# A change to a kernel

A Trainium2 kernel in raw Bass. Each change is traced through the code before it is run; then its result is given, and at the end why.

## The inputs

From the reference program:

~~~python
kernel_name = 'mk_prb_d1_jaxref_r8_7be27f'
_drawn_inputs = setup_inputs
def setup_inputs(seed: int=0):
    np.random.seed(seed)
    _w = jnp.asarray
    def _L0_attn_setup():
        import jax, jax.numpy as jnp
        import numpy as np
        N, L, D_IN, H, HD, D_OUT = (4, 256, 128, 16, 64, 128)
        DIM = H * HD
        key = jax.random.key(seed)
        ks = jax.random.split(key, 5)
        s_in = 1.0 / np.sqrt(D_IN)
        s_d = 1.0 / np.sqrt(DIM)
        return {'data': jax.random.normal(ks[0], (N, L, D_IN), jnp.float32), 'W_qkv': jax.random.uniform(ks[1], (D_IN, 3 * DIM), jnp.float32, -s_in, s_in), 'b_qkv': jax.random.uniform(ks[2], (3 * DIM,), jnp.float32, -s_in, s_in), 'W_out': jax.random.uniform(ks[3], (DIM, D_OUT), jnp.float32, -s_d, s_d), 'b_out': jax.random.uniform(ks[4], (D_OUT,), jnp.float32, -s_d, s_d)}
    _L0_attn_in = _L0_attn_setup()
    def _L0_ffn_setup():
        import jax, jax.numpy as jnp
        import numpy as np
        from jax import lax
        T, B, I, M, O = (32, 64, 128, 128, 128)
        def _xavier(key, shape):
            fan_out, fan_in = shape
            limit = float(np.sqrt(6.0 / (fan_in + fan_out)))
            return jax.random.uniform(key, shape, jnp.float32, -limit, limit)
        key = jax.random.key(seed)
        ks = jax.random.split(key, 9)
        x = jax.random.normal(ks[0], (T, B, I), jnp.float32)
        return {'x': x, 'wf': _xavier(ks[1], (M, I)), 'uf': _xavier(ks[2], (M, M)), 'bf': jnp.zeros((M,), jnp.float32), 'wi': _xavier(ks[3], (M, I)), 'ui': _xavier(ks[4], (M, M)), 'bi': jnp.zeros((M,), jnp.float32), 'wc': _xavier(ks[5], (M, I)), 'uc': _xavier(ks[6], (M, M)), 'bc': jnp.zeros((M,), jnp.float32), 'wo': _xavier(ks[7], (O, I)), 'uo': _xavier(ks[8], (O, M)), 'bo': jnp.zeros((O,), jnp.float32), 'in_c': jnp.zeros((M,), jnp.float32)}
    _L0_ffn_in = _L0_ffn_setup()
    _d = {'L0_attn_data': _L0_attn_in['data'], 'L0_attn_W_qkv': _L0_attn_in['W_qkv'], 'L0_attn_b_qkv': _L0_attn_in['b_qkv'], 'L0_attn_W_out': _L0_attn_in['W_out'], 'L0_attn_b_out': _L0_attn_in['b_out'], 'L0_ffn_wf': _L0_ffn_in['wf'], 'L0_ffn_uf': _L0_ffn_in['uf'], 'L0_ffn_bf': _L0_ffn_in['bf'], 'L0_ffn_wi': _L0_ffn_in['wi'], 'L0_ffn_ui': _L0_ffn_in['ui'], 'L0_ffn_bi': _L0_ffn_in['bi'], 'L0_ffn_wc': _L0_ffn_in['wc'], 'L0_ffn_uc': _L0_ffn_in['uc'], 'L0_ffn_bc': _L0_ffn_in['bc'], 'L0_ffn_wo': _L0_ffn_in['wo'], 'L0_ffn_uo': _L0_ffn_in['uo'], 'L0_ffn_bo': _L0_ffn_in['bo'], 'L0_ffn_in_c': _L0_ffn_in['in_c']}
    _x0 = _d['L0_attn_data']
    _d['L0_attn_data'] = jax.random.normal(jax.random.fold_in(jax.random.key(seed), 1), (8, 512, 128), dtype=_x0.dtype)
    del _x0
    return _d
def setup_inputs(seed=0):
    import zlib
    import numpy as np
    out = dict(_drawn_inputs(seed))
    spreads = {'L0_ffn_bf': (0.0, 0.736),
     'L0_ffn_bi': (0.0, 0.698),
     'L0_ffn_bc': (0.0, 0.1),
     'L0_ffn_bo': (0.0, 0.1),
     'L0_ffn_in_c': (0.0, 0.8)}
    factors = {'L0_attn_W_qkv': 3.775, 'L0_attn_b_out': 3.666}
    for name, (base, spread) in spreads.items():
        noise = np.random.default_rng([zlib.crc32(name.encode()), seed]).standard_normal(out[name].shape)
        drawn = base * np.exp(spread * noise) if base else spread * noise
        out[name] = jnp.asarray(drawn.astype(out[name].dtype))
    for name, factor in factors.items():
        out[name] = (out[name] * factor).astype(out[name].dtype)
    return out
~~~

## The kernel

This version passes the check below. Parts that the changes do not touch are left out, as marked.

~~~python
import concourse.bass as bass
from concourse import mybir
from contextlib import ExitStack
def build_block(nc, data, W_qkv, b_qkv, W_out, b_out, wf, uf, bf, wi, ui, bi, wc, uc, bc, wo, uo, bo, in_c, out):
    f32 = mybir.dt.float32
    f32r = mybir.dt.float32r
    ALU = mybir.AluOpType
    ACT = mybir.ActivationFunctionType
    AX = mybir.AxisListType
    P = 128
    N, L, D = data.shape
    DIM = W_qkv.shape[1] // 3
    PAIRS = DIM // P
    HD = P // 2
    TB = L // P
    SCALE = float(HD) ** -0.5
    EPS = 1e-5
    HALVES = 2
    BIASES = 3 * PAIRS + 6
    B_V, B_OUT, B_F, B_I, B_C, B_O, IN_C = 2 * PAIRS, 3 * PAIRS, 25, 26, 27, 28, 29
    OWN = [slice(0, HD), slice(HD, P)]
    AUX = [slice(0, 1), slice(HD, HD + 1)]
    W_PARTS = (2, 0, 1)
# ... lines 24 to 27 left out
    with ctx:
        def sb(name, shape, dt=f32):
            return ctx.enter_context(nc.sbuf_tensor(name, shape, dt))
        def sem(name):
            return ctx.enter_context(nc.semaphore(name))
# ... lines 33 to 38 left out
        XH = sb("XH", [P, N, L], f32r)
        XL = sb("XL", [P, N, L], f32r)
        WH = sb("WH", [P, 3 * DIM], f32r)
        WL = sb("WL", [P, 3 * DIM], f32r)
        WO = sb("WO", [P, PAIRS, D])
        VALL = sb("VALL", [P, TB, DIM])
        XSH = sb("XSH", [P, L], f32r)
        XSL = sb("XSL", [P, L], f32r)
        QH = sb("QH", [P, 4, L], f32r)
        QL = sb("QL", [P, 4, L], f32r)
        KH = sb("KH", [P, 4, L], f32r)
        KL = sb("KL", [P, 4, L], f32r)
        MROW = sb("MROW", [P, 2, L], f32r)
        ONEROW = sb("ONEROW", [P, P], f32r)
        PSUMK = sb("PSUMK", [P, 2, L])
        R16 = sb("R16", [P, L // 32])
        RD = sb("RD", [P, L])
        AT = sb("AT", [P, PAIRS, L])
        OT = sb("OT", [P, L])
        TI = sb("TI", [P, L])
        TG = sb("TG", [P, L])
        RES = sb("RES", [P, TB, D])
        gwH = sb("gwH", [P, 8, P], f32r)
        gwL = sb("gwL", [P, 8, P], f32r)
        DH = sb("DH", [P, L], f32r)
        DL = sb("DL", [P, L], f32r)
        NM = sb("NM", [P, 2 * TB])
        TM = sb("TM", [2 * TB, P])
        epst = sb("epst", [P, 1])
        x_all = probs[:, 1, :, :, :].rearrange("p a b l -> p (a b l)").rearrange("p (n b d) -> p n b d", n=N, d=D)
        rest = probs[:, 0, :, :, :].rearrange("p a b l -> p (a b l)")
        W_raw = rest[:, 0:3 * DIM]
        w_raw = rest[:, 3 * DIM:3 * DIM + 8 * P].rearrange("p (w i) -> p w i", w=8)
        xn = [AT[:, a, :].rearrange("p (b d) -> p b d", d=D) for a in (0, 1, 5, 6)]
        brow = AT[0:32, 2, 0:P]
        stats = AT[:, 3, 0:6 * N * TB].rearrange("p (n b c) -> p n b c", b=TB, c=6)
        mv = AT[:, 4, 0:2 * N * TB].rearrange("p (n b c) -> p n b c", b=TB, c=2)
        std = AT[:, 4, 2 * P:2 * P + N * TB].rearrange("p (n b) -> p n b", b=TB)
        rstd = AT[:, 4, 3 * P:3 * P + N * TB].rearrange("p (n b) -> p n b", b=TB)
        state, tf, ti, tg = OT[:, :], RES[:, :, :].rearrange("p b d -> p (b d)"), TI[:, :], TG[:, :]
        st = ctx.enter_context(nc.psum_tensor("st", [P, 2, 2, L], f32))
        mx = ctx.enter_context(nc.psum_tensor("mx", [P, 2, L], f32))
        pv = ctx.enter_context(nc.psum_tensor("pv", [P, L], f32))
        misc = ctx.enter_context(nc.psum_tensor("misc", [P, L], f32))
        first_v = [st[:, tb // 2, tb % 2, :] for tb in range(TB)]
        first_q, first_k = [pv[:, :], st[:, 0, 0, :], mx[:, 0, :]], [misc[:, :], st[:, 0, 1, :], mx[:, 1, :]]
        q_bank, k_bank = st[:, 0, 0, :], pv[:, :]
        GATES = (1, 2, 0)
        gate_banks = [st[:, 0, 1, :], st[:, 1, 0, :], mx[:, 1, :]]
        x_banks = [mx[:, 0, :], mx[:, 1, :]] + [st[:, 1, 0, :], st[:, 1, 1, :], pv[:, :], misc[:, :]] * 2
        w_banks = [st[:, 0, 1, :], st[:, 0, 0, :]]
        passed_sp = sem("passed_sp")
        ld_x0 = sem("ld_x0")
        ld_b, ld_x, ld_w, ld_wo = sem("ld_b"), sem("ld_x"), sem("ld_w"), sem("ld_wo")
        ld_W = [sem("ld_Wq"), sem("ld_Wk"), sem("ld_Wv")]
        id0, id1, ones_set, pads_set, eps_set = sem("id0"), sem("id1"), sem("ones_set"), sem("pads_set"), sem("eps_set")
        bias_tr, bias_col, bias_half, bias_fold, bias_fin = (sem("bias_tr"), sem("bias_col"), sem("bias_half"),
                                                             sem("bias_fold"), sem("bias_fin"))
        gw_tr, gw_hi, gw_lo = sem("gw_tr"), sem("gw_hi"), sem("gw_lo")
        bn_part, bn_done, std_done, rstd_done, xn_done, xt_done, xh_done, xl_done = (
            sem("bn_part"), sem("bn_done"), sem("std_done"), sem("rstd_done"), sem("xn_done"), sem("xt_done"),
            sem("xh_done"), sem("xl_done"))
        wh_done, wl_done = sem("wh_done"), sem("wl_done")
        state_done, state_hi, state_lo, gate_done, t_done, ab_done, h_done, ht_done = (
            sem("state_done"), sem("state_hi"), sem("state_lo"), sem("gate_done"), sem("t_done"), sem("ab_done"),
            sem("h_done"), sem("ht_done"))
        q_done, k_done, v_done, den_done, o_done, tr_done = (
            sem("q_done"), sem("k_done"), sem("v_done"), sem("den_done"), sem("o_done"), sem("tr_done"))
        st_done, mx_done, pv_done = sem("st_done"), sem("mx_done"), sem("pv_done")
        v_evac, q_hi, k_hi, exp_done, pv_evac, o_evac = (
            sem("v_evac"), sem("q_hi"), sem("k_hi"), sem("exp_done"),
            sem("pv_evac"), sem("o_evac"))
        q_lo, k_lo, red_done, max_turned, tm_done, den_used, r16_done, rd_done, out_done = (
# ... lines 112 to 115 left out
        d_xs, d_res, out_rows = sem("d_xs"), sem("d_res"), sem("out_rows")
        def wait(eng, s, value):
            if not (isinstance(value, int) and value <= 0):
                eng.wait_ge(s, value)
        def placed(n, s):
            return (4 * n + s // 2 + 1) * 32
        def batches(eng, step):
            step(0, True, False)
            with eng.Fori(1, N - 1) as n:
                step(n, False, False)
            step(N - 1, False, True)
        block = ctx.enter_context(nc.Block())
        @block.sync
        def _(sp):
# ... lines 130 to 140 left out
            def stage_x(n):
                sp.wait_ge(xl_done, 1 if isinstance(n, int) and n == 0 else N)
                sp.dma_start(XSH[:, :].bitcast(f32), XH[:, n, :].bitcast(f32)).then_inc(d_xs, 16)
                sp.dma_start(XSL[:, :].bitcast(f32), XL[:, n, :].bitcast(f32)).then_inc(d_xs, 16)
            def place_max(n, s):
                t = 8 * n + s
                sp.wait_ge(tm_done, t + 1)
                sp.sem_inc(passed_sp, 1)
                for h in range(2):
                    sp.dma_start(MROW[AUX[h], s % 2, :].bitcast(f32).rearrange("p (b j) -> p b j", j=P),
                                 TM[TB * h:TB * h + TB, :]).then_inc(d_m[s % 2], 16)
            stage_x(0)
            sp.wait_ge(pads_set, 4)
            place_max(0, 0)
            def step(n, first, last):
                for s in range(PAIRS):
                    if s == 0 and not first:
                        sp.wait_ge(state_lo, N + 1)
                        sp.dma_start(RES[:, :, :], data_t[:, n - 1, :, :]).then_inc(d_res, 16)
                    if s == 3 and not first:
                        sp.wait_ge(out_done, n)
                        sp.sem_inc(passed_sp, 1)
                        sp.dma_start(out_t[:, n - 1, :, :], RES[:, :, :]).then_inc(out_rows, 16)
                    if s == 7 and not first:
                        sp.wait_ge(out_rows, 16 * n)
                        sp.sem_inc(passed_sp, 1)
                    if not (last and s == 7):
                        place_max(n, s + 1)
                    if s == 4 and not last:
                        sp.wait_ge(v_done, 8 * n + 8)
                        sp.sem_inc(passed_sp, 1)
                        stage_x(n + 1)
# ... lines 173 to 178 left out
        def _(pool):
# ... lines 180 to 191 left out
            def lo_weights(order):
                i = W_PARTS[order]
                pool.wait_ge(wh_done, order + 1)
                nc.gpsimd.tensor_tensor(WL[:, i * DIM:(i + 1) * DIM], W_raw[:, i * DIM:(i + 1) * DIM],
                                        WH[:, i * DIM:(i + 1) * DIM], ALU.subtract).then_inc(wl_done, 1)
            for order in range(3):
                lo_weights(order)
            def normalise(t, s):
                pool.wait_ge(rd_done, t + 1)
                pool.wait_ge(pv_evac, t + 1)
                nc.gpsimd.tensor_tensor(AT[:, s % PAIRS, :], AT[:, s % PAIRS, :], RD[:, :], ALU.mult).then_inc(norm_done, 1)
            def first_sum(t, s):
                pool.wait_ge(exp_done, 4 * t + 2)
                wait(pool, den_done, t)
                e = probs[:, s % 2, :, :, :]
                nc.gpsimd.tensor_tensor(PSUMK[:, :, :], e[:, :, 0, :], e[:, :, 1, :], ALU.add).then_inc(sum_part, 1)
            def second_sum(t, s):
                pool.wait_ge(exp_done, 4 * t + 3)
                pool.wait_ge(sum_part, 2 * t + 1)
                nc.gpsimd.tensor_tensor(PSUMK[:, :, :], PSUMK[:, :, :], probs[:, s % 2, :, 2, :], ALU.add).then_inc(sum_part, 1)
            def third_sum(t, s):
                pool.wait_ge(exp_done, 4 * t + 4)
                pool.wait_ge(sum_part, 2 * t + 2)
                nc.gpsimd.tensor_tensor(PSUMK[:, :, :], PSUMK[:, :, :], probs[:, s % 2, :, 3, :], ALU.add).then_inc(sum_done, 1)
            def step(n, first, last):
                for s in range(PAIRS):
                    t = 8 * n + s
                    if not (first and s < 1):
                        first_sum(t - 1, s - 1)
                        second_sum(t - 1, s - 1)
                    if not (first and s < 2):
                        normalise(t - 2, s - 2)
                    if not (first and s < 1):
                        third_sum(t - 1, s - 1)
# ... lines 226 to 229 left out
        def _(act):
            act.wait_ge(bias_tr, 1)
            nc.scalar.copy(bcol[:, 0:BIASES], misc[:, 0:BIASES]).then_inc(bias_col, 1)
            def deviation(n0, n1):
                act.wait_ge(bn_done, TB * n1)
                act.wait_ge(eps_set, 1)
                nc.scalar.activation(std[:, n0:n1, :], mv[:, n0:n1, :, 1], ACT.Sqrt, bias=epst[:, :]).then_inc(std_done, 1)
            def hi_x(n):
                act.wait_ge(xt_done, n + 1)
                nc.scalar.copy(XH[:, n, :], x_banks[n]).then_inc(xh_done, 1)
            def hi_weights(order):
                i = W_PARTS[order]
                act.wait_ge(ld_W[i], 16)
                nc.scalar.copy(WH[:, i * DIM:(i + 1) * DIM], W_raw[:, i * DIM:(i + 1) * DIM]).then_inc(wh_done, 1)
            def tanh_gate(s, k):
                g = GATES[k]
                act.wait_ge(gate_done, 3 * s + k + 1)
                nc.scalar.activation((tf, ti, tg)[g], gate_banks[k], ACT.Tanh,
                                     bias=bcol[:, B_C:B_C + 1] if g == 2 else bhalf[:, g:g + 1],
                                     scale=1.0 if g == 2 else 0.5).then_inc(t_done, 1)
            def hi_state(step):
                act.wait_ge(state_done, step + 1)
                nc.scalar.copy(DH[:, :], state).then_inc(state_hi, 1)
            def tanh_h(n):
                act.wait_ge(h_done, n + 1)
                nc.scalar.activation(OT[:, :], mx[:, 1, :], ACT.Tanh, bias=bcol[:, B_O:B_O + 1]).then_inc(ht_done, 1)
            def hi_q(t, s, source=q_bank):
                act.wait_ge(q_done, t + 1)
                wait(act, st_done, 4 * t - 12)
                nc.scalar.activation(QH[:, s % 4, :], source, ACT.Identity,
                                     bias=bcol[:, s % PAIRS:s % PAIRS + 1]).then_inc(q_hi, 1)
            def hi_k(t, s, source=k_bank):
                act.wait_ge(k_done, t + 1)
                wait(act, st_done, 4 * t - 12)
                nc.scalar.activation(KH[:, s % 4, :], source, ACT.Identity,
                                     bias=bcol[:, PAIRS + s % PAIRS:PAIRS + s % PAIRS + 1]).then_inc(k_hi, 1)
            def evac_v(group, half, tb, source=misc):
                act.wait_ge(v_done, group + 1)
                nc.scalar.copy(VALL[:, tb, half * L:(half + 1) * L], source[:, :]).then_inc(v_evac, 1)
            def evac_pv(n, t, s):
                act.wait_ge(pv_done, t + 1)
                if s == 0:
                    wait(act, o_done, n)
                nc.scalar.copy(AT[:, s % PAIRS, :], pv[:, :]).then_inc(pv_evac, 1)
            def exps(t, s, u):
                act.wait_ge(st_done, 4 * t + u + 1)
                wait(act, pv_done, t - 1)
                if u == 3:
                    wait(act, sum_done, t - 1)
                else:
                    wait(act, sum_part, 2 * t - 2 - (1 if u < 2 else 0))
                nc.scalar.activation(probs[:, s % 2, :, u, :], st[:, u % 2, :, :], ACT.Exp,
                                     scale=SCALE).then_inc(exp_done, 1)
# ... lines 283 to 294 left out
            for n in range(2, N):
                hi_x(n)
                if n >= 6:
                    k = n - 6
                    act.wait_ge(gw_tr, k + 1)
                    nc.scalar.mul(gwH[:, 4 * k:4 * k + 4, :], w_banks[k].rearrange("p (w m) -> p w m", m=P),
                                  0.5 if k else 1.0).then_inc(gw_hi, 1)
            act.wait_ge(bias_half, 1)
            act.wait_ge(wl_done, 3)
            act.wait_ge(gw_tr, 2)
            act.wait_ge(xn_done, TB * N)
            def step(n, first, last):
                for s in range(PAIRS):
                    t = 8 * n + s
                    if not (first and s < 2):
                        evac_pv(n - int(s < 2), t - 2, (s - 2) % PAIRS)
                    exps(t, s, 0)
                    if first:
                        hi_state(s)
                    exps(t, s, 1)
                    if not (last and s >= 5):
                        hi_q(t + 3, s + 3)
                        hi_k(t + 3, s + 3)
                    if 1 <= s < 5:
                        evac_v(3 + t, 1, s - 1)
                    elif not (first and s == 0) and not (last and s >= 5):
                        evac_v(3 + t, 0, (s - 5) % PAIRS)
                    if first:
                        for k in range(3):
                            tanh_gate(s, k)
                    if s == 0 and not first:
                        tanh_h(n - 1)
                    if last and s == 7:
                        tanh_h(N - 1)
                    exps(t, s, 2)
                    exps(t, s, 3)
                if first:
                    hi_state(N)
            batches(act, step)
            evac_pv(N - 1, 8 * N - 2, 6)
            evac_pv(N - 1, 8 * N - 1, 7)
        @block.vector
        def _(dve):
            nc.vector.memset(epst[:, :], EPS).then_inc(eps_set, 1)
            def moments(m):
                for k in range(2):
                    n = 2 * m + k
                    for b in range(TB):
                        nc.vector.bn_stats(stats[:, n, b, :], x_all[:, n, b, :]).then_inc(bn_part, 1)
                for k in range(2):
                    n = 2 * m + k
                    for b in range(TB):
                        dve.wait_ge(bn_part, TB * n + b + 1)
                        nc.vector.bn_aggr(mv[:, n, b, :], stats[:, n, b, :]).then_inc(bn_done, 1)
            def inverse_deviation(count, n0, n1):
                dve.wait_ge(std_done, count)
                nc.vector.reciprocal(rstd[:, n0:n1, :], std[:, n0:n1, :]).then_inc(rstd_done, 1)
            def standardise(n):
                dve.wait_ge(rstd_done, 1 if n < 2 else 2)
                wait(dve, xt_done, n - 3)
                for b in range(TB):
                    nc.vector.tensor_scalar(xn[n % 4][:, b, :], x_all[:, n, b, :], mv[:, n, b, 0:1], rstd[:, n, b:b + 1],
                                            ALU.subtract, ALU.mult).then_inc(xn_done, 1)
            def lo_x(n):
                dve.wait_ge(xh_done, n + 1)
                nc.vector.tensor_tensor(XL[:, n, :], x_banks[n], XH[:, n, :], ALU.subtract).then_inc(xl_done, 1)
            def lo_state(step):
                dve.wait_ge(state_hi, step + 1)
                nc.vector.tensor_tensor(DL[:, :], state, DH[:, :], ALU.subtract).then_inc(state_lo, 1)
            def keep(s):
                dve.wait_ge(t_done, 3 * s + 3)
                nc.vector.scalar_tensor_tensor(tf, tf, 1.0, state, ALU.add, ALU.mult).then_inc(ab_done, 1)
            def update(s):
                dve.wait_ge(t_done, 3 * s + 3)
                nc.vector.scalar_tensor_tensor(ti, ti, 1.0, tg, ALU.add, ALU.mult).then_inc(ab_done, 1)
                dve.wait_ge(ab_done, 2 * s + 2)
                nc.vector.scalar_tensor_tensor(state, tf, 0.5, ti, ALU.mult, ALU.add).then_inc(state_done, 1)
            def lo_k(t, s, source=k_bank):
                dve.wait_ge(k_hi, t + 1)
                nc.vector.scalar_tensor_tensor(KL[:, s % 4, :], source,
                                               bcol[:, PAIRS + s % PAIRS:PAIRS + s % PAIRS + 1],
                                               KH[:, s % 4, :], ALU.add, ALU.subtract).then_inc(k_lo, 1)
            def lo_q(t, s, source=q_bank):
                dve.wait_ge(q_hi, t + 1)
                nc.vector.scalar_tensor_tensor(QL[:, s % 4, :], source, bcol[:, s % PAIRS:s % PAIRS + 1],
                                               QH[:, s % 4, :], ALU.add, ALU.subtract).then_inc(q_lo, 1)
            def maxima(t, j):
                if j == 0:
                    wait(dve, max_turned, t)
                dve.wait_ge(mx_done, 4 * t + j + 1)
                nc.vector.tensor_reduce(NM[:, :].rearrange("p (h b) -> p h b", h=2)[:, :, j], mx[:, :, :], AX.X, ALU.max,
                                        negate=True).then_inc(red_done, 1)
            def take_max(n, t, s):
                dve.wait_ge(max_turned, t + 1)
                wait(dve, d_m[(s - 1) % 2], placed(n, s - 1))
                nc.vector.tensor_copy(TM[:, :], mx[0:2 * TB, 0, 0:P]).then_inc(tm_done, 1)
            def divisors(t, source=misc):
                dve.wait_ge(den_done, t + 1)
                wait(dve, norm_done, t)
                nc.vector.transpose(RD[:, :], source[:, :]).then_inc(den_used, 1)
                dve.wait_ge(den_used, t + 1)
                nc.vector.reciprocal(R16[:, :], RD[:, :].rearrange("p (c j) -> p c j", j=32)[:, :, 0]).then_inc(r16_done, 1)
                dve.wait_ge(r16_done, t + 1)
                nc.vector.transpose(RD[:, :].rearrange("p (c j) -> p c j", j=32),
                                    R16[:, :].unsqueeze(2).to_broadcast([P, L // 32, 32])).then_inc(rd_done, 1)
            def join(n, last=False):
                dve.wait_ge(o_done, n + 1)
                dve.wait_ge(ht_done, n + 1)
                nc.vector.scalar_tensor_tensor(OT[:, :], (mx[:, 0, :] if last else mx[:, 1, :]), bfin[:, :], OT[:, :], ALU.add,
                                               ALU.add).then_inc(o_evac, 1)
            def finish(n):
                dve.wait_ge(tr_done, n + 1)
                dve.wait_ge(d_res, 16 * n + 16)
                nc.vector.tensor_tensor(RES[:, :, :], mx[:, 1, :].rearrange("p (b d) -> p b d", d=D), RES[:, :, :],
                                        ALU.add).then_inc(out_done, 1)
            def lo_gates(k):
                dve.wait_ge(gw_hi, k + 1)
                nc.vector.scalar_tensor_tensor(gwL[:, 4 * k:4 * k + 4, :],
                                               w_banks[k].rearrange("p (w m) -> p w m", m=P), 0.5 if k else 1.0,
                                               gwH[:, 4 * k:4 * k + 4, :], ALU.mult, ALU.subtract).then_inc(gw_lo, 1)
            dve.wait_ge(ld_x0, 16)
            moments(0)
            inverse_deviation(1, 0, 2)
# ... lines 418 to 420 left out
            lo_x(1)
            dve.wait_ge(bias_col, 1)
            nc.vector.tensor_scalar(bhalf[:, :], bcol[:, B_F:B_F + 2], 0.5, None, ALU.mult).then_inc(bias_half, 1)
            nc.vector.tensor_scalar(state, bcol[:, IN_C:IN_C + 1].to_broadcast([P, L]), 2.0, None,
                                    ALU.mult).then_inc(state_done, 1)
            dve.wait_ge(ld_x, 16 * (N // 2 - 1))
            for m in range(1, N // 2):
                moments(m)
# ... lines 429 to 434 left out
            for n in range(2, N):
# ... lines 436 to 440 left out
                if n == 2:
                    dve.wait_ge(bias_fold, 1)
                    nc.vector.tensor_tensor(bfin[:, :], st[:, 0, 0, 0:1], bcol[:, B_OUT:B_OUT + 1],
                                            ALU.add).then_inc(bias_fin, 1)
                if n == 5:
                    lo_gates(0)
                if n == 6:
                    take_max(0, 0, 0)
                    maxima(1, 0)
            maxima(1, 1)
            lo_gates(1)
            def step(n, first, last):
                for s in range(PAIRS):
                    t = 8 * n + s
                    if not (last and s == 7):
                        maxima(t + 1, 2)
                    if first:
                        lo_state(s)
                    if not (last and s == 7):
                        maxima(t + 1, 3)
                        take_max(n, t + 1, s + 1)
                    if not (last and s >= 5):
                        lo_q(t + 3, s + 3)
                    if s == 1 and not first:
                        join(n - 1)
                    if s == 2 and not first:
                        finish(n - 1)
                    if not (last and s >= 6):
                        maxima(t + 2, 0)
                    if not (last and s >= 5):
                        lo_k(t + 3, s + 3)
                    if not (last and s >= 6):
                        maxima(t + 2, 1)
                    if not (first and s < 1):
                        divisors(t - 1)
                    if first:
                        keep(s)
                        update(s)
                if first:
                    lo_state(N)
            batches(dve, step)
            divisors(8 * N - 1, st[:, 0, 0, :])
            join(N - 1, True)
            finish(N - 1)
        @block.tensor
        def _(pe):
            def product(dst, terms):
                for i, (stationary, moving) in enumerate(terms):
                    last = nc.tensor.matmul(dst, stationary, moving, start=(i == 0), stop=(i == len(terms) - 1))
                return last
            pe.wait_ge(id1, 1)
            pe.wait_ge(ld_b, 16 * 7)
            nc.tensor.transpose(misc[:, 0:BIASES], brow[0:BIASES, :], ident[0:BIASES, 0:BIASES]).then_inc(bias_tr, 1)
            def turn_x(n):
                pe.wait_ge(xn_done, TB * n + TB)
                if n == 2:
                    pe.wait_ge(v_evac, TB)
                if n == 4:
                    pe.wait_ge(q_lo, 1)
                if n == 5:
                    pe.wait_ge(k_lo, 1)
                if n >= 6:
                    pe.wait_ge(xl_done, n - 3)
                for b in range(TB):
                    last = nc.tensor.transpose(x_banks[n][:, b * P:(b + 1) * P], xn[n % 4][:, b, :], ident[:, :])
                last.then_inc(xt_done, 1)
            def recurrence(g, n, done, at, dst=misc):
                pe.wait_ge(state_hi, at + 1)
                pe.wait_ge(state_lo, at + 1)
                product(dst[:, :], [(gwH[:, g, :], XH[:, n, :]), (gwL[:, g, :], XH[:, n, :]),
                                     (gwH[:, g, :], XL[:, n, :]), (gwH[:, 4 + g, :], DH[:, :]),
                                     (gwL[:, 4 + g, :], DH[:, :]), (gwH[:, 4 + g, :], DL[:, :])]).then_inc(done, 1)
            def project(n, s, column, done, dst):
                nn = n + s // PAIRS
                c = slice(column + (s % PAIRS) * P, column + (s % PAIRS) * P + P)
                product(dst[:, :], [(WH[:, c], XH[:, nn, :]), (WL[:, c], XH[:, nn, :]),
                                     (WH[:, c], XL[:, nn, :])]).then_inc(done, 1)
            def project_v(half, tb, hi=XSH, lo=XSL, dst=misc):
                c = slice(2 * DIM + half * L, 2 * DIM + (half + 1) * L)
                b = slice(tb * P, (tb + 1) * P)
                product(dst[:, :], [(hi[:, b], WH[:, c]), (lo[:, b], WH[:, c]),
                                    (hi[:, b], WL[:, c])]).then_inc(v_done, 1)
            def score_maxima(t, s, b):
                if b == 0:
                    pe.wait_ge(q_hi, t + 1)
                    pe.wait_ge(k_hi, t + 1)
                    wait(pe, tm_done, t)
                wait(pe, red_done, 4 * t + b)
                for h in range(2):
                    last = nc.tensor.matmul(mx[:, h, :], QH[OWN[h], s % 4, b * P:(b + 1) * P], KH[OWN[h], s % 4, :],
                                            start=True, stop=True)
                last.then_inc(mx_done, 1)
            def turn_max(t):
                pe.wait_ge(red_done, 4 * t + 4)
                nc.tensor.transpose(mx[0:2 * TB, 0, 0:P], NM[:, :], ident[:, :]).then_inc(max_turned, 1)
            def scores(n, t, s, u):
                if u == 0:
                    pe.wait_ge(q_lo, t + 1)
                    pe.wait_ge(k_lo, t + 1)
                wait(pe, exp_done, 4 * t + u - 1)
                b = slice(u * P, (u + 1) * P)
                for i, (k, q) in enumerate(((KH, QH), (KH, QL), (KL, QH))):
                    for h in range(2):
                        nc.tensor.matmul(st[:, u % 2, h, :], k[OWN[h], s % 4, b], q[OWN[h], s % 4, :],
                                         start=(i == 0), stop=False)
                if u == 0:
                    pe.wait_ge(d_m[s % 2], placed(n, s))
                for h in range(2):
                    last = nc.tensor.matmul(st[:, u % 2, h, :], ONEROW[OWN[h], :], MROW[OWN[h], s % 2, :],
                                            start=False, stop=True)
                last.then_inc(st_done, 1)
            def values(n, t, s, kb):
                if kb == 0:
                    wait(pe, pv_evac, t)
                    pe.wait_ge(v_evac, 8 * n + (4 if s < 4 else 8))
                if kb % 2 == 0:
                    pe.wait_ge(exp_done, 4 * t + kb + 2)
                for h in range(2):
                    last = nc.tensor.matmul(pv[OWN[h], :], VALL[:, kb, s * P + h * HD:s * P + (h + 1) * HD],
                                            probs[:, s % 2, h, kb, :], start=(kb == 0), stop=(kb == TB - 1))
                if kb == TB - 1:
                    last.then_inc(pv_done, 1)
            def sums(t):
                pe.wait_ge(sum_done, t + 1)
                for h in range(2):
                    last = nc.tensor.matmul(misc[OWN[h], :], ones[:, :], PSUMK[:, h, :], start=True, stop=True)
                last.then_inc(den_done, 1)
            def project_out(dst, pairs=range(PAIRS)):
                for c in pairs:
                    last = nc.tensor.matmul(dst, WO[:, c, :], AT[:, c, :], start=(c == 0), stop=(c == PAIRS - 1))
                if c == PAIRS - 1:
                    last.then_inc(o_done, 1)
            def turn_out(n):
                pe.wait_ge(o_evac, n + 1)
                for b in range(TB):
                    last = nc.tensor.transpose(mx[:, 1, b * P:(b + 1) * P], OT[:, b * P:(b + 1) * P], ident[:, :])
                last.then_inc(tr_done, 1)
            def turn_gates(k):
                pe.wait_ge(ld_w, 16 * 8)
                for i in range(4):
                    last = nc.tensor.transpose(w_banks[k][:, i * P:(i + 1) * P], w_raw[:, 4 * k + i, :], ident[:, :])
                last.then_inc(gw_tr, 1)
# ... lines 583 to 589 left out
            for s in range(3):
                wait(pe, v_evac, 2 * s)
                if s == 2:
                    pe.wait_ge(xl_done, 2)
# ... lines 594 to 606 left out
            pe.wait_ge(q_lo, 3)
            pe.wait_ge(k_lo, 3)
            for m in range(4):
                score_maxima(0, 0, m)
# ... lines 611 to 624 left out
            def step(n, first, last):
                for s in range(PAIRS):
# ... lines 627 to 635 left out
                    if coming:
                        score_maxima(t + 1, s + 1, 3)
                    pe.wait_ge(exp_done, 4 * t + 1)
                    if ahead:
                        project(n, s + 3, 0, q_done, q_bank)
                        wait(pe, pv_evac, t - 1)
                        project(n, s + 3, DIM, k_done, k_bank)
                    if coming:
                        turn_max(t + 1)
                    wait(pe, den_used, t - 1)
                    if s == 5 and not last:
                        pe.wait_ge(d_xs, 32 * n + 64)
                    if 1 <= s < 5:
                        project_v(1, s - 1)
                    elif not (first and s == 0) and not (last and s >= 5):
                        project_v(0, (s - 5) % PAIRS)
                    if first:
                        for k in range(3):
                            if k == 1:
                                pe.wait_ge(exp_done, 4 * t + 2)
                            recurrence(GATES[k], s, gate_done, s, gate_banks[k])
                    if s == 0 and not first:
                        recurrence(3, n - 1, h_done, N, mx[:, 1, :])
                    if s == 1 and not first:
                        pe.wait_ge(norm_done, 8 * n)
                        pe.wait_ge(ht_done, n)
                        project_out(mx[:, 1, :])
                    if s == 2 and not first:
                        turn_out(n - 1)
                    if last and s == 7:
                        recurrence(3, N - 1, h_done, N, mx[:, 1, :])
                        pe.wait_ge(norm_done, 8 * N - 4)
                        project_out(mx[:, 0, :], range(PAIRS - 4))
                    if following and not special:
                        score_maxima(t + 2, s + 2, 0)
                    if ahead:
                        pe.wait_ge(q_lo, t + 4)
                    if first:
                        pe.wait_ge(t_done, 3 * s + 1)
                    scores(n, t, s, 2)
                    if following and special:
                        if first:
                            pe.wait_ge(t_done, 3 * s + 3)
                        elif s == 0:
                            pe.wait_ge(ht_done, n)
                        elif s == 1:
                            pe.wait_ge(o_evac, n)
                        elif s == 2:
                            pe.wait_ge(out_done, n)
                        score_maxima(t + 2, s + 2, 0)
                    scores(n, t, s, 3)
                    if following:
                        score_maxima(t + 2, s + 2, 1)
                    if not (first and s == 0):
                        if not (last and s >= 5):
                            pe.wait_ge(v_evac, 4 + t)
                        elif s > 5:
                            pe.wait_ge(den_used, t - 1)
                        sums(t - 1)
                        if ahead:
                            pe.wait_ge(k_lo, t + 4)
                        for kb in range(TB):
                            values(n - int(s < 1), t - 1, (s - 1) % PAIRS, kb)
            batches(pe, step)
            pe.wait_ge(norm_done, 8 * N - 2)
            project_out(mx[:, 0, :], (PAIRS - 4, PAIRS - 3))
            for kb in range(TB):
                values(N - 1, 8 * N - 1, 7, kb)
                for h in range(2):
                    last = nc.tensor.matmul(st[OWN[h], 0, 0, :], ones[:, :], probs[:, 7 % 2, h, kb, :], start=(kb == 0),
                                            stop=(kb == TB - 1))
            last.then_inc(den_done, 1)
            pe.wait_ge(norm_done, 8 * N - 1)
# ... lines 709 to 712 left out
_INS = ['L0_attn_data', 'L0_attn_W_qkv', 'L0_attn_b_qkv', 'L0_attn_W_out', 'L0_attn_b_out', 'L0_ffn_wf', 'L0_ffn_uf',
        'L0_ffn_bf', 'L0_ffn_wi', 'L0_ffn_ui', 'L0_ffn_bi', 'L0_ffn_wc', 'L0_ffn_uc', 'L0_ffn_bc', 'L0_ffn_wo',
        'L0_ffn_uo', 'L0_ffn_bo', 'L0_ffn_in_c']
def kernel(**inputs):
# ... lines 717 to 722 left out
    for name in _INS:
        a = _np.ascontiguousarray(inputs[name])
        arrays[f"in_{name}_dram"] = a
        args.append(nc.dram_tensor(f"in_{name}_dram", a.shape, _mybir.dt.from_np(a.dtype), kind="ExternalInput").ap())
    shape = arrays["in_L0_attn_data_dram"].shape
    args.append(nc.dram_tensor("out_dram", shape, _mybir.dt.float32, kind="ExternalOutput").ap())
# ... lines 729 to 732 left out
~~~

## The check

Each version is built for the chip and then run in the instruction-level simulator with its race detector on. The run must end, and the outputs must be finite and agree with the reference within bounds. A version can fail by a data race, a semaphore race, a deadlock, NaN or inf, wrong values, a read of memory that it has not written, or a refusal by the build. The simulator fills memory that was never written with NaN and refuses most reads of bytes that still belong to an earlier tile.

## Change 1, to the kernel above

~~~diff
--- before.py
+++ after.py
@@ -55,7 +55,6 @@
         RD = sb("RD", [P, L])
         AT = sb("AT", [P, PAIRS, L])
         OT = sb("OT", [P, L])
-        TI = sb("TI", [P, L])
         TG = sb("TG", [P, L])
         RES = sb("RES", [P, TB, D])
         gwH = sb("gwH", [P, 8, P], f32r)
@@ -75,16 +74,17 @@
         mv = AT[:, 4, 0:2 * N * TB].rearrange("p (n b c) -> p n b c", b=TB, c=2)
         std = AT[:, 4, 2 * P:2 * P + N * TB].rearrange("p (n b) -> p n b", b=TB)
         rstd = AT[:, 4, 3 * P:3 * P + N * TB].rearrange("p (n b) -> p n b", b=TB)
-        state, tf, ti, tg = OT[:, :], RES[:, :, :].rearrange("p b d -> p (b d)"), TI[:, :], TG[:, :]
+        state, tf, tg = OT[:, :], RES[:, :, :].rearrange("p b d -> p (b d)"), TG[:, :]
         st = ctx.enter_context(nc.psum_tensor("st", [P, 2, 2, L], f32))
         mx = ctx.enter_context(nc.psum_tensor("mx", [P, 2, L], f32))
         pv = ctx.enter_context(nc.psum_tensor("pv", [P, L], f32))
         misc = ctx.enter_context(nc.psum_tensor("misc", [P, L], f32))
         first_v = [st[:, tb // 2, tb % 2, :] for tb in range(TB)]
         first_q, first_k = [pv[:, :], st[:, 0, 0, :], mx[:, 0, :]], [misc[:, :], st[:, 0, 1, :], mx[:, 1, :]]
+        first_bank = mx[:, 1, :]
         q_bank, k_bank = st[:, 0, 0, :], pv[:, :]
-        GATES = (1, 2, 0)
-        gate_banks = [st[:, 0, 1, :], st[:, 1, 0, :], mx[:, 1, :]]
+        GATES = (0, 2, 1)
+        gate_banks = [st[:, 0, 1, :], st[:, 1, 0, :], misc[:, :]]
         x_banks = [mx[:, 0, :], mx[:, 1, :]] + [st[:, 1, 0, :], st[:, 1, 1, :], pv[:, :], misc[:, :]] * 2
         w_banks = [st[:, 0, 1, :], st[:, 0, 0, :]]
         passed_sp = sem("passed_sp")
@@ -99,6 +99,7 @@
             sem("bn_part"), sem("bn_done"), sem("std_done"), sem("rstd_done"), sem("xn_done"), sem("xt_done"),
             sem("xh_done"), sem("xl_done"))
         wh_done, wl_done = sem("wh_done"), sem("wl_done")
+        state_kept = sem("state_kept")
         state_done, state_hi, state_lo, gate_done, t_done, ab_done, h_done, ht_done = (
             sem("state_done"), sem("state_hi"), sem("state_lo"), sem("gate_done"), sem("t_done"), sem("ab_done"),
             sem("h_done"), sem("ht_done"))
@@ -244,12 +245,15 @@
             def tanh_gate(s, k):
                 g = GATES[k]
                 act.wait_ge(gate_done, 3 * s + k + 1)
-                nc.scalar.activation((tf, ti, tg)[g], gate_banks[k], ACT.Tanh,
+                nc.scalar.activation(tg if g == 2 else gate_banks[k], gate_banks[k], ACT.Tanh,
                                      bias=bcol[:, B_C:B_C + 1] if g == 2 else bhalf[:, g:g + 1],
                                      scale=1.0 if g == 2 else 0.5).then_inc(t_done, 1)
-            def hi_state(step):
+            def hi_state(step, source=misc[:, :]):
                 act.wait_ge(state_done, step + 1)
-                nc.scalar.copy(DH[:, :], state).then_inc(state_hi, 1)
+                nc.scalar.copy(DH[:, :], source).then_inc(state_hi, 1)
+            def keep_state(s):
+                act.wait_ge(state_done, s + 2)
+                nc.scalar.copy(state, misc[:, :]).then_inc(state_kept, 1)
             def tanh_h(n):
                 act.wait_ge(h_done, n + 1)
                 nc.scalar.activation(OT[:, :], mx[:, 1, :], ACT.Tanh, bias=bcol[:, B_O:B_O + 1]).then_inc(ht_done, 1)
@@ -309,16 +313,14 @@
                     if not (first and s < 2):
                         evac_pv(n - int(s < 2), t - 2, (s - 2) % PAIRS)
                     exps(t, s, 0)
-                    if first:
-                        hi_state(s)
                     exps(t, s, 1)
                     if not (last and s >= 5):
                         hi_q(t + 3, s + 3)
                         hi_k(t + 3, s + 3)
                     if 1 <= s < 5:
-                        evac_v(3 + t, 1, s - 1)
+                        evac_v(3 + t, 1, s - 1, first_bank if first else misc)
                     elif not (first and s == 0) and not (last and s >= 5):
-                        evac_v(3 + t, 0, (s - 5) % PAIRS)
+                        evac_v(3 + t, 0, (s - 5) % PAIRS, first_bank if first else misc)
                     if first:
                         for k in range(3):
                             tanh_gate(s, k)
@@ -328,8 +330,10 @@
                         tanh_h(N - 1)
                     exps(t, s, 2)
                     exps(t, s, 3)
-                if first:
-                    hi_state(N)
+                    if first:
+                        keep_state(s)
+                        hi_state(s + 1)
+            hi_state(0, state)
             batches(act, step)
             evac_pv(N - 1, 8 * N - 2, 6)
             evac_pv(N - 1, 8 * N - 1, 7)
@@ -358,17 +362,19 @@
             def lo_x(n):
                 dve.wait_ge(xh_done, n + 1)
                 nc.vector.tensor_tensor(XL[:, n, :], x_banks[n], XH[:, n, :], ALU.subtract).then_inc(xl_done, 1)
-            def lo_state(step):
+            def lo_state(step, source=misc[:, :]):
                 dve.wait_ge(state_hi, step + 1)
-                nc.vector.tensor_tensor(DL[:, :], state, DH[:, :], ALU.subtract).then_inc(state_lo, 1)
-            def keep(s):
+                nc.vector.tensor_tensor(DL[:, :], source, DH[:, :], ALU.subtract).then_inc(state_lo, 1)
+            def forget(s):
+                dve.wait_ge(t_done, 3 * s + 1)
+                wait(dve, state_kept, s)
+                nc.vector.scalar_tensor_tensor(tf, gate_banks[0], 1.0, state, ALU.add, ALU.mult).then_inc(ab_done, 1)
+            def admit(s):
                 dve.wait_ge(t_done, 3 * s + 3)
-                nc.vector.scalar_tensor_tensor(tf, tf, 1.0, state, ALU.add, ALU.mult).then_inc(ab_done, 1)
+                nc.vector.scalar_tensor_tensor(misc[:, :], misc[:, :], 1.0, tg, ALU.add, ALU.mult).then_inc(ab_done, 1)
             def update(s):
-                dve.wait_ge(t_done, 3 * s + 3)
-                nc.vector.scalar_tensor_tensor(ti, ti, 1.0, tg, ALU.add, ALU.mult).then_inc(ab_done, 1)
                 dve.wait_ge(ab_done, 2 * s + 2)
-                nc.vector.scalar_tensor_tensor(state, tf, 0.5, ti, ALU.mult, ALU.add).then_inc(state_done, 1)
+                nc.vector.scalar_tensor_tensor(misc[:, :], tf, 0.5, misc[:, :], ALU.mult, ALU.add).then_inc(state_done, 1)
             def lo_k(t, s, source=k_bank):
                 dve.wait_ge(k_hi, t + 1)
                 nc.vector.scalar_tensor_tensor(KL[:, s % 4, :], source,
@@ -449,35 +455,36 @@
                     maxima(1, 0)
             maxima(1, 1)
             lo_gates(1)
+            lo_state(0, state)
             def step(n, first, last):
                 for s in range(PAIRS):
                     t = 8 * n + s
                     if not (last and s == 7):
                         maxima(t + 1, 2)
-                    if first:
-                        lo_state(s)
-                    if not (last and s == 7):
                         maxima(t + 1, 3)
                         take_max(n, t + 1, s + 1)
                     if not (last and s >= 5):
                         lo_q(t + 3, s + 3)
+                    if first:
+                        lo_k(t + 3, s + 3)
+                        forget(s)
+                        admit(s)
                     if s == 1 and not first:
                         join(n - 1)
                     if s == 2 and not first:
                         finish(n - 1)
                     if not (last and s >= 6):
                         maxima(t + 2, 0)
-                    if not (last and s >= 5):
+                    if first:
+                        update(s)
+                    elif not (last and s >= 5):
                         lo_k(t + 3, s + 3)
                     if not (last and s >= 6):
                         maxima(t + 2, 1)
+                    if first:
+                        lo_state(s + 1)
                     if not (first and s < 1):
                         divisors(t - 1)
-                    if first:
-                        keep(s)
-                        update(s)
-                if first:
-                    lo_state(N)
             batches(dve, step)
             divisors(8 * N - 1, st[:, 0, 0, :])
             join(N - 1, True)
@@ -642,17 +649,20 @@
                         project(n, s + 3, DIM, k_done, k_bank)
                     if coming:
                         turn_max(t + 1)
-                    wait(pe, den_used, t - 1)
+                    if not first:
+                        pe.wait_ge(den_used, t - 1)
                     if s == 5 and not last:
                         pe.wait_ge(d_xs, 32 * n + 64)
                     if 1 <= s < 5:
-                        project_v(1, s - 1)
+                        project_v(1, s - 1, dst=first_bank if first else misc)
                     elif not (first and s == 0) and not (last and s >= 5):
-                        project_v(0, (s - 5) % PAIRS)
+                        project_v(0, (s - 5) % PAIRS, dst=first_bank if first else misc)
                     if first:
                         for k in range(3):
                             if k == 1:
                                 pe.wait_ge(exp_done, 4 * t + 2)
+                            if k == 2:
+                                wait(pe, den_used, t - 1)
                             recurrence(GATES[k], s, gate_done, s, gate_banks[k])
                     if s == 0 and not first:
                         recurrence(3, n - 1, h_done, N, mx[:, 1, :])
@@ -671,11 +681,11 @@
                     if ahead:
                         pe.wait_ge(q_lo, t + 4)
                     if first:
-                        pe.wait_ge(t_done, 3 * s + 1)
+                        pe.wait_ge(ab_done, 2 * s + 1)
                     scores(n, t, s, 2)
                     if following and special:
                         if first:
-                            pe.wait_ge(t_done, 3 * s + 3)
+                            wait(pe, v_evac, 4 + s if s else 0)
                         elif s == 0:
                             pe.wait_ge(ht_done, n)
                         elif s == 1:
@@ -683,19 +693,27 @@
                         elif s == 2:
                             pe.wait_ge(out_done, n)
                         score_maxima(t + 2, s + 2, 0)
+                    if first:
+                        pe.wait_ge(t_done, 3 * s + 2)
                     scores(n, t, s, 3)
                     if following:
                         score_maxima(t + 2, s + 2, 1)
-                    if not (first and s == 0):
+                    if not first:
                         if not (last and s >= 5):
                             pe.wait_ge(v_evac, 4 + t)
                         elif s > 5:
                             pe.wait_ge(den_used, t - 1)
                         sums(t - 1)
-                        if ahead:
-                            pe.wait_ge(k_lo, t + 4)
+                    if ahead:
+                        pe.wait_ge(k_lo, t + 4)
+                    if not (first and s == 0):
                         for kb in range(TB):
                             values(n - int(s < 1), t - 1, (s - 1) % PAIRS, kb)
+                    if first:
+                        pe.wait_ge(state_lo, s + 2)
+                        pe.wait_ge(state_kept, s + 1)
+                        if s > 0:
+                            sums(t - 1)
             batches(pe, step)
             pe.wait_ge(norm_done, 8 * N - 2)
             project_out(mx[:, 0, :], (PAIRS - 4, PAIRS - 3))
~~~

### Trace

1. Hunks in order.
 - The SBUF tensor `TI` goes.
 - `first_bank = mx[:,1,:]` is new. `GATES` becomes (0,2,1): forget in st01, candidate in st10, input in `misc`.
 - The semaphore `state_kept` is new.
 - `tanh_gate` works in place in PSUM, except the candidate, which goes to TG.
 - `hi_state` reads `misc`. `keep_state` copies `misc` to OT. ScalarE calls both at the end of each first step, with `hi_state(0, state)` ahead of the batches.
 - `evac_v` and `project_v` use mx1 in the first batch.
 - VectorE gets `forget`, `admit`, `update`, and `lo_state` from `misc`. `lo_k` moves ahead of them.
 - PE: `den_used` moves to gate k=2. The waits before scores 2, scores 3 and `score_maxima` change. `sums` moves to the step's end behind `state_lo` and `state_kept`.

2. Names and arithmetic. The remaining printed lines do not use `ti`. With 2c held as state, `(tf+1)*state*0.5 + (ti+1)*tg` is unchanged. Gate g still picks `gwH[:, g]` and `bhalf[:, g]`: k=0 gives g=0 (forget), k=1 gives g=2 with scale 1 and B_C, k=2 gives g=1. `forget` uses `gate_banks[0]`, `admit` uses `misc` = `gate_banks[2]`. The mapping agrees.

3. Operand rules. `forget` has st01 in PSUM and OT in SBUF. `admit` has `misc` and TG. `update` has tf and `misc`. `lo_state` has `misc` and DH. Each has one PSUM tensor input, the most the Trainium skill's PSUM page permits for VectorE. Outputs to PSUM are fp32, the 4-byte width that page asks for. ScalarE reading and writing one bank in one instruction is a single engine. SBUF shrinks by one tile.

4. st01 at s=0. PE waits `exp_done` 1, so exps 0 has read it, then recurrence k=0 gives `gate_done` 1, tanh gives `t_done` 1, and `forget` waits `t_done` 1 and gives `ab_done` 1. Scores 2 overwrites st0 behind `ab_done >= 2s+1` = 1. At s=3 that is 7: six increments from steps 0 to 2, then forget(3). At s=7, 15. Closed. st00 (q) is covered by `q_lo` t+4.

5. st10. Recurrence k=1 follows `exp_done` 4t+2. Scores 3 waits `t_done >= 3s+2`, the tanh of k=1. The candidate then lives in TG. Could the next step's tanh overwrite TG before `admit` reads? ScalarE has passed `state_done` s+2 in `keep_state` by then, and that increment follows `admit`. Closed.

6. `misc` within a step, s=1. PE waits `den_used` 0 (skipped; no sums was issued at s=0), but state 1 was in `misc`: PE passed `state_lo` 2 and `state_kept` 1 at the end of s=0. Recurrence k=2 gives `gate_done` 6, tanh `t_done` 6, `admit` `ab_done` 4, and `update` waits 4 and gives `state_done` 3. `keep_state(1)` waits 3, then `hi_state(2)` gives `state_hi` 3, and `lo_state(2)` waits 3. PE waits `state_lo` 3 and `state_kept` 2, then sums(0) overwrites `misc`. divisors(0) waits `den_done` 1. At s=2 PE waits `den_used` 1 before k=2, exactly divisors(0). At s=7 it waits 6 = divisors(5). No two engines are in this bank together.

7. `misc` at s=0. Earlier users include the bias transpose, first_k[0] and x_banks[5]. Does recurrence k=2 meet a late reader? It needs `state_hi` 1 and `state_lo` 1. `hi_state(0, state)` follows all `hi_x` on ScalarE, and `lo_state(0, state)` follows `lo_gates(1)` and every `lo_x` on VectorE, both strict FIFO queues. Part of the prologue is left out, but every printed reader precedes these.

8. Leaving the first batch, t=8. `project_v` returns to `misc` behind `den_used >= 7`. Step 7 issued sums(6), so divisors(6) makes it 7. sums(7) then waits `v_evac` 12 and ScalarE's group 11 gives 12. Closed.

9. OT. The initial write gives `state_done` 1, and VectorE reaches forget(0) after `state_hi` 1, which rests on it. `keep_state(s)` writes OT after `state_done` s+2, past forget(s). forget(s+1) waits `state_kept` s+1. tanh_h(0) is later on ScalarE. DH and DL are rewritten only after `gate_done` 3s+3, the last recurrence reading them. The final recurrence asks for `state_hi` and `state_lo` 9: hi_state(0) plus eight in the steps is 9, and SP's `state_lo` N+1 = 9 likewise.

10. mx1. `project_v` at s=1 follows `turn_max(2)`, which waits `red_done` 12, so maxima over mx[2] j=3 have finished. evac_v(4) makes `v_evac` 5, and PE waits `4 + s` = 5 before score_maxima(3, ., 0). s=7 waits 11 = group 10. s=0 has no V and waits for nothing. `special` is defined in a left-out line; with the earlier version using mx1 as a gate bank at each first step, only the special branch protected it, so it covers them all. take_max reads mx0, another bank.

11. The removed `v_evac` 4+t before sums in the first batch: did it also order VALL? `values` waits `v_evac` 4 or 8 itself. evac_v for half 0 starts at s=5, after values of pair 3 in PE order at s=4. Closed.

12. pv. `k_lo >= t+4` now also binds at s=0, value 4. lo_k(3) is issued before forget(0), so it is supplied. Values then overwrite pv only after both k readers.

13. Cycle test, step s of the first batch. VectorE: maxima(t+1,2), (t+1,3), take_max, lo_q, lo_k, forget, admit, maxima(t+2,0), update, maxima(t+2,1), lo_state, divisors.
 - PE reaches k=2 needing last step's divisors and this step's maxima, which VectorE issues ahead of admit, so admit can run.
 - Scores 2 needs forget. score_maxima(t+2,0) needs take_max(t+1) and ScalarE's evac_v, which precedes the tanhs. maxima(t+2,0) and update follow.
 - Scores 3 needs `t_done` 3s+2, available. score_maxima(t+2,1) needs maxima(t+2,0).
 - ScalarE: exps 2, exps 3, then keep_state. lo_state follows. PE's last sums waits on it, after values were issued. divisors(t-1) comes after lo_state and waits on those sums.
 - Pool: third_sum(t-1) waits normalise(t-2), needing `rd_done` t-1 from the previous step's divisors and `pv_evac` t-1 from the start of this ScalarE step. divisors(t-1) waits `norm_done` t-1, the same normalise.
 
 No cycle. exps 3 of step t waits `sum_done` t-1, supplied by third_sum(t-2).

14. Before the loop: VectorE's `lo_state(0, state)` waits for ScalarE, which waits `gw_tr` 2, `wl_done` 3, `xn_done` 32 and `bias_half`, all issued earlier on their queues as far as printed. `hi_state(0)` no longer stands behind exps.

15. tf in RES: forget(s+1) overwrites it after `state_kept` s+1, past update(s). SP loads RES only after `state_lo` 9. Closed.

16. Weighing: no fault found. The riskiest new access is sums(t-1) writing `misc`, where the state lives; `pe.wait_ge(state_lo, s + 2)` with `state_kept` closes it. The left-out prologue and `special` leave a small doubt. The forecast is a pass.

Verdict before the run: it passes the check (chance of passing: 88 in 100).

### Result

The version passed the check. It also gave the right result on a Trainium2 chip.

## Why change 1 passed

A near version failed with a data race:

~~~text
PsumBankConflict: PSUM bank conflict (core 0): DVE READ(misc) and the earlier Activation READ(misc) both use PSUM bank 7, partitions 0-31, and nothing orders them: the earlier instruction is Activation instruction #38 and engine DVE is only synchronized with Activation instructions through #37.
Prior Instruction I-763 : ACT TensorCopy out=[dt.float32@OT_set:[[512, 128], [1, 512]]] in=[dt.float32@misc_set:[[512, 128], [1, 512]]]  update:S[state_kept]++1
[cut]
~~~

From that version to this one:

~~~diff
--- before.py
+++ after.py
@@ -252,5 +252,6 @@
                 act.wait_ge(state_done, step + 1)
                 nc.scalar.copy(DH[:, :], source).then_inc(state_hi, 1)
-            def keep_state():
+            def keep_state(s):
+                act.wait_ge(state_done, s + 2)
                 nc.scalar.copy(state, misc[:, :]).then_inc(state_kept, 1)
             def tanh_h(n):
@@ -331,6 +332,6 @@
                     exps(t, s, 3)
                     if first:
+                        keep_state(s)
                         hi_state(s + 1)
-                        keep_state()
             hi_state(0, state)
             batches(act, step)
~~~

The bank most exposed is `misc`, which holds the new state while ScalarE copies it twice and VectorE reads it in `lo_state`. In this version `keep_state(s)` is issued before `hi_state(s + 1)`. `lo_state(s + 1)` waits `state_hi` s+2, the increment of the later copy. The Trainium skill's PSUM page states that ScalarE's queue is strict FIFO. The last copy's increment therefore also covers the `keep_state` read.

The near version issued `hi_state(s + 1)` first and `keep_state()` after it. The message names the copy into `OT` with `state_kept` as Activation #38, while VectorE was synchronized only through #37. #37 is likely the `hi_state` copy and the DVE read likely `lo_state`, since that wait stops exactly one copy short. The swap closes the gap. The added `act.wait_ge(state_done, s + 2)` replaces the ordering that `keep_state` formerly got from the wait in `hi_state` ahead of it.

The deciding rule comes from that page and the message: two engines may not be in one bank and quadrant together, reads against reads included. Reusing `misc` for `sums` is guarded separately by PE's waits on `state_lo` s+2 and `state_kept` s+1.

The trace in hindsight. The forecast was right. Step 6 decided it: it follows `keep_state(1)`, then `hi_state(2)`, then `lo_state(2)` waiting 3, and ends "No two engines are in this bank together". It does not say that this depends on the order of the two copies, and step 16 ranks `sums` as the riskiest access instead of the `lo_state` read. Recounted: `state_done` 3 after update(1), `den_used` 6 at s=7 from divisors(0) to (5), `v_evac` 12 at t=8. Steps 7, 10 and 14 rest partly on left-out lines (the prologue and `special`); the pass settles those doubts for this run.

To carry over. When a PSUM bank is copied twice by one engine before another engine reads it, check that the reader's wait covers the last of those copies, because read against read on one bank and quadrant is also a conflict.
